# A change to a kernel

A Trainium2 kernel in raw Bass. Each change is traced through the code before it is run; then its result is given, and at the end why.

## The inputs

The reference program's inputs, by name, type and shape:

~~~text
x: float32 [4, 512, 128]
ctx_1024: float32 [4, 154, 128]
mask_Bx1xSxS2_ik1: int32 [4, 1, 512, 154]
L0_attn_Wk: float32 [128, 128]
L0_attn_Wq: float32 [128, 128]
L0_attn_Wv: float32 [128, 128]
L0_xattn_wq: float32 [128, 128]
L0_xattn_bq: float32 [128]
L0_xattn_wk: float32 [128, 128]
L0_xattn_bk: float32 [128]
L0_xattn_wv: float32 [128, 128]
L0_xattn_bv: float32 [128]
L0_xattn_wo: float32 [128, 128]
L0_xattn_bo: float32 [128]
L0_ffn_Wq: float32 [128, 128]
L0_ffn_bq: float32 [128]
L0_ffn_Wk: float32 [128, 128]
L0_ffn_bk: float32 [128]
L0_ffn_Wv: float32 [128, 128]
L0_ffn_bv: float32 [128]
L0_ffn_Wo: float32 [128, 128]
L0_ffn_bo: float32 [128]
L0_ffn_Wg: float32 [128, 8]
L0_ffn_bg: float32 [8]
L0_ffn_W1: float32 [8, 128, 512]
L0_ffn_b1: float32 [8, 512]
L0_ffn_W2: float32 [8, 512, 128]
L0_ffn_b2: float32 [8, 128]
L0_ffn_g1: float32 [128]
L0_ffn_be1: float32 [128]
L0_ffn_g2: float32 [128]
L0_ffn_be2: float32 [128]
~~~

## The kernel

This version passes the check below. Parts that the changes do not touch are left out, as marked.

~~~python
from contextlib import ExitStack
import numpy as np
import concourse.bass as bass
from concourse import mybir
F32 = mybir.dt.float32
F32R = mybir.dt.float32r
BF16 = mybir.dt.bfloat16
I32 = mybir.dt.int32
ALU = mybir.AluOpType
ACT = mybir.ActivationFunctionType
AX = mybir.AxisListType
P = 128
B = 4
S = 512
T = S // P
D = 128
# ... lines 17 to 19 left out
G = H // HG
# ... lines 21 to 23 left out
NE = 8
FF = 512
FC = FF // P
NJ = NE * FC
# ... lines 28 to 32 left out
ROW_XBQ, ROW_XBK, ROW_FBQ, ROW_FBK, ROW_G1, ROW_BE1 = range(NJ, NJ + 6)
NROWS = NJ + 6
COL_FBQR, COL_FBKR = NROWS, NROWS + 1
VEC_XBV, VEC_XBO, VEC_FBV, VEC_FBO, VEC_G2, VEC_BE2 = range(6)
def shape_constants():
# ... lines 38 to 64 left out
    misc[:, 8:8 + T * NE] = np.tile(NE - np.arange(NE), T)[None, :]
    return dict(eye=eye, tri=tri, sel=sel, rep=rep, rot=rot, cos=cos, sin=sin, misc=misc)
class Own:
    def __init__(self, eng, sem):
        self.eng, self.sem, self.n = eng, sem, 0
    def inc(self, ins):
        self.n += 1
        return ins.then_inc(self.sem, 1)
    def wait(self):
# ... lines 74 to 96 stand in the diff
        if name == label:
            return range(n, n + count)
        n += count
    assert label == "all" and n == NJ, (label, n)
    return range(NJ)
def gap_downs(label):
    js = gap_chunks(label)
    flush = label in MOE_FLUSH or label == "all"
    prior = js.start > 0 and not any(gap_chunks(f).stop == js.start for f in MOE_FLUSH)
    first = js.start - 1 if prior else js.start
    return range(first, js.stop if flush else max(js.stop - 1, first))
# ... lines 108 to 122 stand in the diff
        def sb(name, shape, dt=F32):
            return stack.enter_context(nc.sbuf_tensor(name, shape, dt))
        def sem(name):
            return stack.enter_context(nc.semaphore(name))
# ... lines 127 to 137 left out
        rank = misc[:, 8:8 + T * NE].rearrange("p (t e) -> p t e", t=T)
# ... lines 139 to 143 left out
        wg = sb("wg", [P, NE])
        w1 = sb("w1", [P, NE, FF])
        w2 = sb("w2", [P, NJ, D])
        b2 = sb("b2", [NE, D])
        cols = sb("cols", [P, NROWS + 2])
        vecs = sb("vecs", [P, 6, D])
        bg = sb("bg", [P, NE])
# ... lines 151 to 198 left out
        x2 = sb("x2", [P, T, D])
# ... lines 200 to 202 left out
        gt = sb("gt", [P, 10, T, NE])
        gs = sb("gs", [P, 9, T])
        comb = sb("comb", [P, T, NE])
        combT = sb("combT", [NE, S])
# ... lines 207 to 212 left out
        bank = [banks[:, i, :] for i in range(8)]
        k = {name: sem(name) for name in (
# ... lines 215 to 224 left out
            "x_s1", "x_max", "x_q2_mm", "x_q2_act", "x_q2_dve", "x_s2", "x_exp", "x_st", "x_expt", "x_av", "x_ot",
            "o_turned", "on_ready", "on_turned", "onT_ready", "o_proj", "x2b_ready", "hat3b_ready",
            "f_proj", "f_vp", "f_rope", "f_full", "f_hi", "f_lo", "f_v", "f_st_mm", "f_qst0", "f_st", "f_s1", "f_max",
            "f_q2_mm", "f_q2", "f_s2", "f_exp", "f_av", "f_ot", "f_ot3",
            "g_logits", "g_biased", "g_shift", "g_exp", "g_comb", "g_turned", "combT_ready", "comb_stored", "comb_loaded",
            "h_ready", "h_act", "y_part", "y_scaled", "rT_added", "r_turned", "end_hat", "end_scaled",
            "out_ready", "out_stored", "dve_own",
        )}
        block = stack.enter_context(nc.Block())
        def bc(v):
            return vecs[:, v, :].unsqueeze(1).to_broadcast([P, T, D])
        def blk(hh):
# ... lines 237 to 243 stand in the diff
            first = P if t == 1 else 0
            return bank[A_BANKS[t]][:, first:first + (t + 1) * P]
        def diagonal(hh):
            return kbd[blk(hh), :, hh, :].rearrange("p (b g) k -> p b g k", b=2)
# ... lines 248 to 250 left out
        def _(sp):
# ... lines 252 to 255 left out
            loads = [
# ... lines 257 to 264 left out
                (rows[ROW_B1:NJ, :], w["L0_ffn_b1"].rearrange("e (c p) -> (e c) p", p=P)),
# ... lines 266 to 273 left out
            expert_loads = [
                (w1[:], w["L0_ffn_W1"].rearrange("e d f -> d e f")),
                (w2[:], w["L0_ffn_W2"].rearrange("e (c p) d -> p (e c) d", p=P)),
            ]
            assert len(loads) == N_LOADS
# ... lines 279 to 285 left out
            def load_batch(b):
                if b < B:
                    sp.wait_ge(k["a_done"], b)
                    load_x(b)
                    sp.wait_ge(k["c_turned"], b)
                    load_ctx(b)
                    sp.wait_ge(k["mb_ready"], b)
                    load_mask(b)
            def load_comb(p, e):
                if NE * p + e:
                    sp.wait_ge(k["y_scaled"], NE * p + e)
                sp.dma_start(combB[:], comb_dram[p, e].partition_broadcast(P)).then_inc(k["comb_loaded"], 16)
# ... lines 298 to 300 left out
            for dst, src in loads:
                sp.dma_start(dst, src).then_inc(k["loaded"], 16)
            load_ctx(0)
            load_mask(0)
# ... lines 305 to 318 stand in the diff
        @block.gpsimd
        def _(pool):
            for tile in (kbd, ktail, nm):
                pool.memset(tile[:].bitcast(F32), 0.0).then_inc(k["zeroed"], 1)
# ... lines 323 to 330 left out
            def rstd_of(n, b):
                pool.wait_ge(k[f"ln_var{n}"], b + 1)
                pool.tensor_tensor(rstd[:, n, :], ve[:, n, :], exponent, ALU.pow).then_inc(k[f"ln_rstd{n}"], 1)
            def add_experts(p, label):
                if p < 0:
                    return
                for e in gap_experts(label):
                    if p == B - 1 and e == NE - 1:
                        continue
                    pool.wait_ge(k["y_scaled"], NE * p + e + 1)
                    if e == 0:
                        if p:
                            pool.wait_ge(k["r_turned"], p)
                        pool.tensor_tensor(rT[:], x1T[:, p % 2, :], ys[:], ALU.add).then_inc(k["rT_added"], 1)
                    else:
                        pool.wait_ge(k["rT_added"], NE * p + e)
                        pool.tensor_tensor(rT[:], rT[:], ys[:], ALU.add).then_inc(k["rT_added"], 1)
            def tail(p):
                n = p + 1
                add_experts(p - 1, "ta")
                if n < B:
                    rstd_of(1, n)
                    pool.tensor_tensor(xab[:], xa[:], bc(VEC_XBO), ALU.add).then_inc(k["xab_ready"], 1)
                add_experts(p - 1, "tb")
                add_experts(p - 1, "tc")
                if p >= 0:
                    rstd_of(3, p)
                add_experts(p - 1, "td")
                add_experts(p - 1, "te")
                add_experts(p - 1, "tf")
            def gate_exp(p):
                pool.wait_ge(k["g_shift"], p + 1)
                pool.tensor_tensor(gs[:, 6, :], euler[:], gs[:, 5, :], ALU.pow).then_inc(k["g_exp"], 1)
            def end(p):
                pool.wait_ge(k["end_hat"], T * (p + 1))
# ... lines 366 to 383 stand in the diff
                pool.tensor_tensor(x2b[:, n % 2], x2[:], bc(VEC_BE2), ALU.add).then_inc(k["x2b_ready"], 1)
# ... lines 385 to 391 stand in the diff
            tail(-1)
            for n in range(B):
# ... lines 394 to 401 stand in the diff
        def _(act):
            def gelus(p, label):
                if p < 0:
                    return
                for j in gap_chunks(label):
                    act.wait_ge(k["h_ready"], NJ * p + j + 1)
                    if j >= 2:
                        act.wait_ge(k["y_part"], NJ * p + j - 1)
                    elif p:
                        act.wait_ge(k["y_part"], NJ * p)
                    act.activation(hT[:, j % 2, :], bank[h_bank(j)], ACT.Gelu,
                                   bias=cols[:, ROW_B1 + j:ROW_B1 + j + 1]).then_inc(k["h_act"], 1)
# ... lines 414 to 421 left out
            def a_probs_turned(n):
                if n:
                    act.wait_ge(k["f_av"], T * G * n)
                for t in range(T):
                    act.wait_ge(k["a_turned"], T * n + max(t, 1) + 1)
                    act.activation(pTa[:, t, 0:(t + 1) * P], a_scores(t), ACT.Copy).then_inc(k["a_probsT"], 1)
            def tail(p):
# ... lines 429 to 433 left out
                gelus(p - 1, "ta")
                gelus(p - 1, "tb")
                if after:
                    act.wait_ge(k["on_turned"], 2 * p + 2)
                    act.activation(onT[:], bank[4], ACT.Copy).then_inc(k["onT_ready"], 1)
                if ahead:
                    act.wait_ge(k["c_turned"], n + 1)
                    act.activation(ctxT[:], bank[0][:, 0:KC], ACT.Copy).then_inc(k["ctxT_ready"], 1)
                    act.wait_ge(k["m_turned"], n + 1)
                    act.activation(mT[:], bank[2].bitcast(BF16)[:, 0:S], ACT.Copy).then_inc(k["mT_ready"], 1)
                    act.activation(mTt[0:KT0, :], bank[2].bitcast(BF16)[0:KT0, S:2 * S], ACT.Copy).then_inc(k["mT_ready"], 1)
                gelus(p - 1, "tc")
# ... lines 446 to 449 left out
                gelus(p - 1, "td")
                if ahead:
# ... lines 452 to 456 left out
                    act.activation(hatT[:], bank[4], ACT.Copy).then_inc(k["ln_T1"], 1)
                gelus(p - 1, "te")
# ... lines 459 to 465 left out
                gelus(p - 1, "tf")
                if ahead:
                    for g in (0, 2):
                        act.wait_ge(k["x_qst_mm"], G * n + g + 1)
                        act.activation(qst[:, g, :], bank[XQ_BANKS[g]], ACT.Copy).then_inc(k["x_qst"], 1)
            def comb_turned(p):
# ... lines 472 to 488 stand in the diff
                    if g >= 2:
# ... lines 490 to 500 stand in the diff
                act.activation(onT[:], bank[0], ACT.Copy).then_inc(k["onT_ready"], 1)
                gelus(p, "w2")
                gelus(p, "w3")
                act.wait_ge(k["ln_turned2"], n + 1)
                act.activation(hatT[:], bank[0], ACT.Copy).then_inc(k["ln_T2"], 1)
                gelus(p, "w4")
                gelus(p, "w5a")
                act.wait_ge(k["f_full"], 2 * n + 1)
                act.activation(qhi[:], rope_f[:, 0, :], ACT.Copy).then_inc(k["f_hi"], 1)
# ... lines 510 to 518 stand in the diff
                    act.activation(qst[:, g, :], bank[ST_BANKS[2 * g]], ACT.Copy).then_inc(k["f_st"], 1)
                    act.wait_ge(k["f_st_mm"], 2 * (G * b + g) + 2)
                    act.activation(kst[:, g, :], bank[ST_BANKS[2 * g + 1]], ACT.Identity, bias=ones_row).then_inc(k["f_st"], 1)
# ... lines 522 to 529 stand in the diff
                    for c in range(T):
                        for i in range(2):
                            act.wait_ge(k["f_s2"], NEXP * b + (g * T + c) * 2 + i + 1)
                            if g * T + c >= 2:
# ... lines 534 to 538 left out
                        if g and c == 0:
                            act.wait_ge(k["f_av"], T * G * b + g * T)
                            act.activation(ot[:, g - 1, :], bank[3], ACT.Copy).then_inc(k["f_ot"], 1)
            tail(-1)
            for n in range(B):
# ... lines 544 to 549 stand in the diff
        def _(dve):
            own = Own(dve, k["dve_own"])
            dve.wait_ge(k["front_loaded"], 16 * N_FRONT_LOADS)
# ... lines 553 to 574 left out
            def scale_experts(p, label):
                if p < 0:
                    return
                for e in gap_experts(label):
                    dve.wait_ge(k["y_part"], NJ * p + FC * (e + 1))
                    dve.wait_ge(k["comb_loaded"], 16 * (NE * p + e + 1))
                    if p or e:
                        dve.wait_ge(k["rT_added"], NE * p + e)
                    dve.tensor_tensor(ys[:], bank[Y_BANK], combB[:], ALU.mult).then_inc(k["y_scaled"], 1)
# ... lines 584 to 608 left out
            def tail(p):
# ... lines 610 to 617 left out
                scale_experts(p - 1, "ta")
# ... lines 619 to 635 left out
                scale_experts(p - 1, "tb")
                scale_experts(p - 1, "tc")
# ... lines 638 to 668 left out
                scale_experts(p - 1, "td")
                scale_experts(p - 1, "te")
# ... lines 671 to 674 left out
                scale_experts(p - 1, "tf")
# ... lines 676 to 679 left out
                if after:
                    gate_step(p, 0)
            def per_token(i):
                return gs[:, i, :].unsqueeze(2).to_broadcast([P, T, NE])
            def gate_step(p, i):
                flat = lambda j: gt[:, j]
                if i == 0:
                    dve.wait_ge(k["g_logits"], p + 1)
                    dve.tensor_tensor(flat(2), bank[3][:, 0:T * NE].rearrange("p (t e) -> p t e", e=NE),
                                      bg[:].unsqueeze(1).to_broadcast([P, T, NE]), ALU.add).then_inc(k["g_biased"], 1)
                    return
                own.wait()
                if i == 1:
                    dve.wait_ge(k["g_biased"], p + 1)
                    own.inc(dve.reduce_max(gs[:, 1, :], flat(2), AX.X))
                elif i == 2:
                    own.inc(dve.tensor_tensor(flat(3), flat(2), per_token(1), ALU.is_equal))
                elif i == 3:
                    own.inc(dve.tensor_tensor(flat(5), flat(3), rank, ALU.mult))
                elif i == 4:
                    own.inc(dve.reduce_max(gs[:, 2, :], flat(5), AX.X))
                elif i == 5:
                    own.inc(dve.tensor_tensor(flat(4), flat(5), per_token(2), ALU.is_equal))
                elif i == 6:
                    own.inc(dve.scalar_tensor_tensor(flat(8), flat(4), NEG, flat(2), ALU.mult, ALU.add))
                elif i == 7:
                    own.inc(dve.reduce_max(gs[:, 3, :], flat(8), AX.X))
                elif i == 8:
                    dve.tensor_tensor(gs[:, 5, :], gs[:, 3, :], gs[:, 1, :], ALU.subtract).then_inc(k["g_shift"], 1)
                    own.inc(dve.tensor_tensor(flat(6), flat(8), per_token(3), ALU.is_equal))
                elif i == 9:
                    own.inc(dve.tensor_tensor(flat(9), flat(6), rank, ALU.mult))
                elif i == 10:
                    own.inc(dve.reduce_max(gs[:, 4, :], flat(9), AX.X))
                elif i == 11:
                    own.inc(dve.tensor_tensor(flat(7), flat(9), per_token(4), ALU.is_equal))
                elif i == 12:
                    dve.wait_ge(k["g_exp"], p + 1)
                    own.inc(dve.tensor_scalar(gs[:, 0, :], gs[:, 6, :], 1.0, None, ALU.add))
                elif i == 13:
                    own.inc(dve.reciprocal(gs[:, 7, :], gs[:, 0, :]))
                elif i == 14:
                    own.inc(dve.tensor_tensor(gs[:, 8, :], gs[:, 6, :], gs[:, 7, :], ALU.mult))
                    own.inc(dve.tensor_tensor(flat(0), flat(4), per_token(7), ALU.mult))
                elif i == 15:
                    own.inc(dve.tensor_tensor(flat(1), flat(7), per_token(8), ALU.mult))
                else:
                    dve.tensor_tensor(comb[:], flat(0), flat(1), ALU.add).then_inc(k["g_comb"], 1)
            def end_step(p, i):
                rows_in = bank[Y_BANK].rearrange("p (t d) -> p t d", t=T)
                if i == 0:
                    dve.wait_ge(k["r_turned"], p + 1)
                    ln_stats(4, rows_in)
                elif i == 1:
                    ln_moments(4)
                else:
# ... lines 736 to 762 stand in the diff
                dve.wait_ge(k["x_kbd_dve"], 2 * (n + 1))
# ... lines 764 to 780 stand in the diff
                scale_experts(p, "w1")
                scale_experts(p, "w2")
                dve.wait_ge(k["xab_ready"], n + 1)
                dve.wait_ge(k["o_proj"], 2 * n + 1)
                own.inc(dve.tensor_tensor(x2[:].rearrange("p t d -> p (t d)"), bank[4],
                                          xab[:].rearrange("p t d -> p (t d)"), ALU.add))
                own.wait()
                ln_stats(2, x2)
                ln_moments(2)
                scale_experts(p, "w3")
                ln_rows(2, n, x2, hat3, k["ln_hat2"])
                scale_experts(p, "w4")
# ... lines 793 to 802 left out
                scale_experts(p, "w5a")
                scale_experts(p, "w5b")
                for i, hi, lo in ((0, qhi, qlo), (1, khi, klo)):
                    dve.wait_ge(k["f_hi"], 2 * n + i + 1)
                    dve.tensor_tensor(lo[:], rope_f[:, i, :], hi[:], ALU.subtract).then_inc(k["f_lo"], 1)
# ... lines 808 to 813 stand in the diff
                        dve.wait_ge(k["f_s1"], H * T * b + (g * T + t) * HG + hh + 1)
                        dve.tensor_reduce(nm[:, t, g, BLK * hh:BLK * hh + 1], bank[s1_bank(g, t, hh)],
# ... lines 816 to 821 stand in the diff
                dve.tensor_tensor(vf[:].rearrange("p t h c -> p (t h) c")[:, :, 0:DH],
                                  bank[3].rearrange("p (n d) -> p n d", d=DH),
                                  vecs[:, VEC_FBV, :].unsqueeze(1).to_broadcast([P, T, D]).rearrange("p t (h d) -> p t h d", d=DH),
# ... lines 825 to 859 left out
            mask_bias(0)
            tail(-1)
            for n in range(B):
# ... lines 863 to 875 stand in the diff
            end_step(B - 1, 2)
            dve.wait_ge(k["end_hat"], T * B)
            dve.tensor_tensor(outb[:], outb[:], bc(VEC_G2), ALU.mult).then_inc(k["end_scaled"], 1)
# ... lines 879 to 882 left out
        def _(pe):
            pe.wait_ge(k["front_loaded"], 16 * N_FRONT_LOADS)
            def keep_warm(n, i):
                for _ in range(n):
                    pe.matmul(bank[i], eye_r[:], sel_r[:, 0].rearrange("p g q -> p (g q)"), start=True, stop=True)
# ... lines 888 to 898 stand in the diff
            def down(p, j):
                e, c = divmod(j, FC)
                if c == 0:
                    if e:
                        pe.wait_ge(k["y_scaled"], NE * p + e)
                    elif p:
                        pe.wait_ge(k["end_hat"], T * p)
                pe.wait_ge(k["h_act"], NJ * p + j + 1)
                pe.matmul(bank[Y_BANK], w2[:, FC * e + c, :], hT[:, j % 2, :], start=(c == 0),
                          stop=(c == FC - 1)).then_inc(k["y_part"], 1)
            def experts(p, label):
                if p < 0:
                    keep_warm(4 * len(gap_chunks(label)), H_BANKS[0])
                    return
                downs = gap_downs(label)
                for j in gap_chunks(label):
                    up(p, j)
                    if j - 1 in downs:
                        down(p, j - 1)
                if downs and (label in MOE_FLUSH or label == "all"):
                    down(p, downs[-1])
# ... lines 920 to 1007 left out
            def gate_logits(p):
                pe.wait_ge(k["ln_T3"], p + 1)
                for t in range(T):
                    ins = pe.matmul(bank[3][:, t * NE:(t + 1) * NE], x1T[:, p % 2, t * P:(t + 1) * P], wg[:], start=True, stop=True)
                ins.then_inc(k["g_logits"], 1)
            def turn_comb(p, i):
                pe.wait_ge(k["g_comb"], p + 1)
                for t in range(T):
                    ins = pe.transpose(bank[i][0:NE, t * P:(t + 1) * P], comb[:, t, :], eye[:])
                ins.then_inc(k["g_turned"], 1)
            def end_rows(p):
                tokens = lambda t: slice(t * P, (t + 1) * P)
                if p < B - 1:
                    pe.wait_ge(k["rT_added"], NE * (p + 1))
                    for t in range(T):
                        pe.matmul(bank[Y_BANK][:, tokens(t)], rT[:, tokens(t)], eye[:], start=(t == 0),
                                  stop=False, skip_group_check=True)
                    for t in range(T):
                        ins = pe.matmul(bank[Y_BANK][:, tokens(t)], combT[:, tokens(t)], b2[:], start=False,
                                        stop=True, skip_group_check=True)
                else:
                    pe.wait_ge(k["y_scaled"], NE * (p + 1))
                    for t in range(T):
                        pe.matmul(bank[Y_BANK][:, tokens(t)], combT[:, tokens(t)], b2[:], start=(t == 0),
                                  stop=False, skip_group_check=True)
                    for t in range(T):
                        pe.matmul(bank[Y_BANK][:, tokens(t)], ys[:, tokens(t)], eye[:], start=False,
                                  stop=False, skip_group_check=True)
                    pe.wait_ge(k["rT_added"], NE * (p + 1) - 1)
                    for t in range(T):
                        ins = pe.matmul(bank[Y_BANK][:, tokens(t)], rT[:, tokens(t)], eye[:], start=False,
                                        stop=True, skip_group_check=True)
                ins.then_inc(k["r_turned"], 1)
            def tail(p):
# ... lines 1042 to 1047 left out
                experts(p - 1, "ta")
# ... lines 1049 to 1060 left out
                experts(p - 1, "tb")
# ... lines 1062 to 1066 left out
                experts(p - 1, "tc")
# ... lines 1068 to 1071 left out
                experts(p - 1, "td")
# ... lines 1073 to 1075 left out
                experts(p - 1, "te")
# ... lines 1077 to 1080 left out
                if after:
                    turn_rows(3, p, on, 3)
                experts(p - 1, "tf")
                if ahead:
# ... lines 1085 to 1107 stand in the diff
                    for h, i in enumerate((a, c)):
# ... lines 1109 to 1124 stand in the diff
                    ins.then_inc(k["x_q2_mm"], 1)
                def x_sums(g):
# ... lines 1127 to 1133 stand in the diff
                                  stop=False, skip_group_check=True)
                    pe.matmul(acc, vxt[:, g, :], pxt[:, g % 2, :], start=False, stop=True,
                              skip_group_check=True).then_inc(k["x_av"], 1)
                for g in range(G):
                    for i in range(2):
# ... lines 1139 to 1152 stand in the diff
                        ins.then_inc(k["x_s2"], 1)
                    if g:
# ... lines 1155 to 1165 stand in the diff
                for t in range(T):
                    turn_heads(t, X_HEAD_BANKS[t])
                experts(p, "w1")
                turn_normalised(n, 0, 0)
                experts(p, "w2")
                project_heads(n, 0, wx[:, 3, :], 4)
                experts(p, "w3")
                turn_rows(2, n, hat3, 0)
                experts(p, "w4")
                pe.wait_ge(k["ln_T2"], n + 1)
                for i in range(2):
                    pe.matmul(bank[1 + 2 * i], wf[:, i, :], hatT[:], start=True, stop=True).then_inc(k["f_proj"], 1)
# ... lines 1178 to 1187 stand in the diff
                if i % 2:
                    ins.then_inc(k["f_st_mm"], 1)
            def self_attention(b):
                def wait_slot(c):
# ... lines 1192 to 1199 left out
                    wait_slot(RING_ORDER.index((g, t, hh)))
                    pe.matmul(bank[s1_bank(g, t, hh)], qst[blk(hh), g, t * P:(t + 1) * P], kst[blk(hh), g, :],
                              start=True, stop=True).then_inc(k["f_s1"], 1)
                def q2(g):
# ... lines 1204 to 1209 stand in the diff
                                        stop=(t == T - 1), skip_group_check=True)
                    ins.then_inc(k["f_q2_mm"], 1)
                def s2(g, c, i):
                    m = (g * T + c) * 2 + i
                    if m >= 2:
                        pe.wait_ge(k["f_exp"], NEXP * b + m - 1)
                    if i == 0 and (g < G - 1 or b == B - 1):
                        keep_warm(1, 4)
# ... lines 1218 to 1231 left out
                pe.wait_ge(k["f_st"], (2 * G - 1) * b + 1)
                pe.wait_ge(k["f_qst0"], b + 1)
                for t in range(T):
                    for i in range(2):
# ... lines 1236 to 1257 stand in the diff
                        ga, ta = divmod((g + 1) * T + c + 1, T)
                        for i in range(2):
                            if i and g * T + c == 0:
                                pe.wait_ge(k["f_st"], (2 * G - 1) * (b + 1))
# ... lines 1262 to 1267 left out
                            if ga < G:
                                s1(ga, ta, 2 * i)
                                s1(ga, ta, 2 * i + 1)
# ... lines 1271 to 1278 left out
                        if g == G - 1 and b + 1 < B:
# ... lines 1280 to 1282 left out
                            elif c == 1:
                                front_keys_queries(b + 1)
                            elif c == 2:
# ... lines 1286 to 1299 left out
            ins.then_inc(k["rot_cols"], 1)
            pe.wait_ge(k["setup_done"], 1)
            tail(-1)
            for n in range(B):
# ... lines 1304 to 1314 stand in the diff
    "L0_ffn_bk", "L0_ffn_Wv", "L0_ffn_bv", "L0_ffn_Wo", "L0_ffn_bo", "L0_ffn_Wg", "L0_ffn_bg", "L0_ffn_W1",
    "L0_ffn_b1", "L0_ffn_W2", "L0_ffn_b2", "L0_ffn_g1", "L0_ffn_be1", "L0_ffn_g2", "L0_ffn_be2",
]
def kernel(**inputs):
# ... lines 1319 to 1332 left out
    comb = nc.dram_tensor("gate_weights", (B, NE, S), F32, kind="Internal").ap()
# ... lines 1334 to 1337 left out
~~~

## The check

Each version is built for the chip and then run in the instruction-level simulator with its race detector on. The run must end, and the outputs must be finite and agree with the reference within bounds. A version can fail by a data race, a semaphore race, a deadlock, NaN or inf, wrong values, a read of memory that it has not written, or a refusal by the build. The simulator fills memory that was never written with NaN and refuses most reads of bytes that still belong to an earlier tile. The race detector takes semaphore waits and drains, with what follows from them, as order. Queue order serves between TensorE's matmuls and transposes, except in the row-tile case below; on another engine it does not order a compute instruction's write after an earlier compute instruction's read, whatever the distance. It also counts as data races, when nothing orders them, two engines on one PSUM bank and 32-partition quadrant, reads included; two matmuls from different row tiles of one tiling mode into one bank and quadrant; and two Pool instructions in which different Q7 cores both read or both write the same 16 partitions, the cores being counted from each operand's start partition. A wait on an engine's compute instruction covers its earlier compute instructions. Most reads of SBUF or PSUM bytes last written under another tensor's name are refused, padding included.

## Change 1, to the kernel above

~~~diff
--- before.py
+++ after.py
@@ -74,23 +74,25 @@
         if self.n:
             self.eng.wait_ge(self.sem, self.n)
 H_BANKS, Y_BANK = (6, 5), 7
-SINGLE_BANK = 4
 NEXP = 2 * G * T
 PAIRS = ((0, 1), (4, 5), (2, 3))
 UNITS = [(t, g) for t in range(T) for g in range(G)]
-COMB_POS = 12
 RING = 3
 RING_ORDER = [(0, t, hh) for t in range(T) for hh in range(HG)]
 for _g in range(G):
     _next = [(_g + 1, t, hh) for t in range(T) for hh in range(HG) if _g + 1 < G]
     RING_ORDER += _next[:2] + [(_g,)] + _next[2:]
-ST_BANKS = (3, 4, 5, 6, 7, 4, 5, 6)
+ST_BANKS = (3, 4, 5, 3, 4, 5, 6, 7)
 N_FRONT_LOADS = 6
 N_LOADS = 16 + 6 + 7
-MOE_GAPS = (("x0", 0), ("x1", 1), ("x2", 1), ("x3", 1), ("xq", 1),
-            ("w0", 1), ("w1", 1), ("w2", 2), ("w3", 4), ("w4", 2), ("w5a", 2), ("w5b", 2), ("w6", 2),
-            ("ta", 1), ("tb", 2), ("tc", 2), ("td", 3), ("te", 2), ("tf", 2))
-MOE_FLUSH = ("w6", "tf")
+MOE_GAPS = (("w0", 2), ("w1", 2), ("w2", 2), ("w3", 3), ("w4", 2), ("w5a", 2), ("w5b", 2), ("w6", 1), ("w7", 0),
+            ("o0", 1), ("o1", 1), ("o2", 1), ("o3", 1),
+            ("ta", 1), ("tb", 2), ("tc", 2), ("td", 2), ("te", 1), ("tf", 0),
+            ("x0", 1), ("x1", 1), ("x2", 1), ("x3", 1), ("xq", 0))
+MOE_FLUSH = ("w7", "o3", "xq")
+X_GAPS = ("x0", "x1", "x2", "x3", "xq")
+X_GAP_AT = {3: "x0", 7: "x1", 11: "x2", 15: "x3"}
+ONE_H_BANK = ("o0", "o1", "o2", "o3", "x0", "x1", "x2", "x3")
 def gap_chunks(label):
     n = 0
     for name, count in MOE_GAPS:
@@ -108,15 +110,18 @@
 def gap_experts(label):
     return [j // FC for j in gap_downs(label) if j % FC == FC - 1]
 def h_bank(j):
-    return H_BANKS[0] if j < SINGLE_BANK else H_BANKS[j % 2]
+    for label in ONE_H_BANK:
+        if j in gap_chunks(label):
+            return H_BANKS[0]
+    return H_BANKS[j % 2]
+def h_free(j):
+    return max([i + 1 for i in range(j) if h_bank(i) == h_bank(j)], default=0)
+EXPERTS_BEFORE_F = gap_chunks("o3").stop // FC
+assert EXPERTS_BEFORE_F * FC == gap_chunks("o3").stop
 def s1_bank(g, t, hh):
     return RING_ORDER.index((g, t, hh)) % RING
 def q2_bank(g):
     return RING_ORDER.index((g,)) % RING
-def unit_pos(u):
-    return u + (u >= COMB_POS)
-def units_done_at(pos):
-    return min(len(UNITS), pos + 1 - (pos >= COMB_POS))
 def build(nc, x, ctx_in, mask, w, consts, comb_dram, out):
     stack = ExitStack()
     with stack:
@@ -237,7 +242,7 @@
             return slice(BLK * hh, BLK * (hh + 1))
         A_BANKS = (1, 1, 2, 0)
         XQ_BANKS = (1, 2, 4, 5)
-        XQ2_BANKS = (2, 3, 0, 1)
+        XQ2_BANKS = (4, 5, 2, 3)
         X_SUM_BANKS = (3, 3, 3, 0)
         X_HEAD_BANKS = (4, 1, 2, 3)
         def a_scores(t):
@@ -305,14 +310,15 @@
             for dst, src in expert_loads:
                 sp.dma_start(dst, src).then_inc(k["experts_loaded"], 16)
             load_batch(1)
+            load_batch(2)
             for p in range(B):
                 sp.wait_ge(k["combT_ready"], p + 1)
                 sp.dma_start(comb_dram[p], combT[:]).then_inc(k["comb_stored"], 16)
                 sp.wait_ge(k["comb_stored"], 16 * (p + 1))
-                load_comb(p, 0)
-                load_batch(p + 2)
-                for e in range(1, NE):
+                for e in range(NE):
                     load_comb(p, e)
+                    if e == EXPERTS_BEFORE_F:
+                        load_batch(p + 3)
                 sp.wait_ge(k["out_ready"], p + 1)
                 sp.dma_start(out[p].rearrange("(t p) d -> p t d", p=P), outb[:]).then_inc(k["out_stored"], 16)
             sp.wait_ge(k["out_stored"], 16 * B)
@@ -366,18 +372,19 @@
                 pool.tensor_tensor(outb[:], outb[:], bc(VEC_G2), ALU.mult).then_inc(k["end_scaled"], 1)
                 pool.wait_ge(k["end_scaled"], p + 1)
                 pool.tensor_tensor(outb[:], outb[:], x2b[:, p % 2], ALU.add).then_inc(k["out_ready"], 1)
+            def finish(p):
+                rstd_of(4, p)
+                end(p)
             def cross(n):
                 p = n - 1
-                if p >= 1:
-                    rstd_of(4, p - 1)
+                for label in X_GAPS:
+                    add_experts(p - 1, label)
+                if n + 1 < B:
+                    rstd_of(0, n + 1)
                 if p >= 0:
                     gate_exp(p)
                 if p >= 1:
-                    end(p - 1)
-                for label in ("x0", "x1", "x2", "x3", "xq"):
-                    add_experts(p, label)
-                if n + 1 < B:
-                    rstd_of(0, n + 1)
+                    finish(p - 1)
                 for label in ("w0", "w1", "w2"):
                     add_experts(p, label)
                 rstd_of(2, n)
@@ -385,7 +392,7 @@
                 add_experts(p, "w3")
                 pool.wait_ge(k["ln_turned2"], n + 1)
                 pool.tensor_tensor(hat3[:], hat3[:], bc(VEC_FBO), ALU.add).then_inc(k["hat3b_ready"], 1)
-                for label in ("w4", "w5a", "w5b", "w6"):
+                for label in ("w4", "w5a", "w5b", "w6", "w7", "o0", "o1", "o2", "o3"):
                     add_experts(p, label)
             rstd_of(0, 0)
             pool.wait_ge(k["loaded"], 16 * N_LOADS)
@@ -394,8 +401,9 @@
                 cross(n)
                 tail(n)
             gate_exp(B - 1)
-            rstd_of(4, B - 2)
-            end(B - 2)
+            for label in X_GAPS:
+                add_experts(B - 2, label)
+            finish(B - 2)
             add_experts(B - 1, "all")
             rstd_of(4, B - 1)
         @block.scalar
@@ -472,17 +480,11 @@
                 act.wait_ge(k["g_turned"], p + 1)
                 if p:
                     act.wait_ge(k["comb_stored"], 16 * p)
-                bnk = PAIRS[COMB_POS % 3][0] if p < B - 1 else 0
-                act.activation(combT[:], bank[bnk][0:NE, :], ACT.Copy).then_inc(k["combT_ready"], 1)
+                act.activation(combT[:], bank[H_BANKS[0]][0:NE, :], ACT.Copy).then_inc(k["combT_ready"], 1)
             def cross(n):
                 p = n - 1
-                gelus(p, "x0")
-                gelus(p, "x1")
-                gelus(p, "x2")
-                if p >= 0:
-                    comb_turned(p)
-                gelus(p, "x3")
-                gelus(p, "xq")
+                for label in X_GAPS:
+                    gelus(p - 1, label)
                 act.wait_ge(k["x_q2_mm"], G * n + 1)
                 act.activation(q2st[:, 0, :], bank[XQ2_BANKS[0]], ACT.Copy).then_inc(k["x_q2_act"], 1)
                 for g in range(G):
@@ -490,11 +492,13 @@
                         act.wait_ge(k["x_av"], G * n + g - 1)
                     for i in range(2):
                         act.wait_ge(k["x_s2"], 2 * G * n + 2 * g + i + 1)
-                        a = PAIRS[1 - i][0]
+                        a = PAIRS[i][0]
                         act.activation(px[:, g % 2, 2 * i:2 * i + 2, :], banks[:, a:a + 2, :], ACT.Exp,
                                        scale=SCALE_H).then_inc(k["x_exp"], 1)
                     act.wait_ge(k["x_st"], G * n + g + 1)
                     act.activation(pxt[:, g % 2, :], bank[2], ACT.Exp, scale=SCALE_H).then_inc(k["x_expt"], 1)
+                if p >= 0:
+                    comb_turned(p)
                 gelus(p, "w0")
                 gelus(p, "w1")
                 act.wait_ge(k["on_turned"], 2 * n + 1)
@@ -510,9 +514,9 @@
                 gelus(p, "w5b")
                 act.wait_ge(k["f_full"], 2 * n + 2)
                 act.activation(khi[:], rope_f[:, 1, :], ACT.Copy).then_inc(k["f_hi"], 1)
+                gelus(p, "w6")
                 act.wait_ge(k["f_st_mm"], 2 * G * n + 2)
                 act.activation(kst[:, 0, :], bank[ST_BANKS[1]], ACT.Identity, bias=ones_row).then_inc(k["f_st"], 1)
-                gelus(p, "w6")
             def self_attention(b):
                 def copy_stacks(g):
                     act.wait_ge(k["f_st_mm"], 2 * (G * b + g) + 1)
@@ -522,8 +526,12 @@
                 def copy_q2(g):
                     act.wait_ge(k["f_q2_mm"], G * b + g + 1)
                     act.activation(q2st[:, g, :], bank[q2_bank(g)], ACT.Copy).then_inc(k["f_q2"], 1)
+                gelus(b - 1, "o0")
+                gelus(b - 1, "o1")
                 copy_stacks(1)
                 copy_stacks(2)
+                gelus(b - 1, "o2")
+                gelus(b - 1, "o3")
                 copy_q2(0)
                 copy_stacks(3)
                 for g in range(G):
@@ -544,6 +552,8 @@
                 cross(n)
                 self_attention(n)
                 tail(n)
+            for label in X_GAPS:
+                gelus(B - 2, label)
             comb_turned(B - 1)
             gelus(B - 1, "all")
         @block.vector
@@ -736,27 +746,18 @@
                     if p:
                         dve.wait_ge(k["out_stored"], 16 * p)
                     ln_rows(4, p, rows_in, outb, k["end_hat"])
-            GATE_STEPS = ((1,), (2, 3), (4, 5), (6,), (7, 8), (9, 10), (11,), (12, 13), (14,), (15, 16))
-            END_STEPS = {0: 0, 1: 1, 3: 2}
             def cross(n):
                 p = n - 1
                 for u, (t, g) in enumerate(UNITS):
-                    pos = unit_pos(u)
-                    a = PAIRS[pos % 3][0]
+                    a = PAIRS[u % 3][0]
                     dve.wait_ge(k["x_s1"], len(UNITS) * n + u + 1)
                     dve.tensor_reduce(
                         nm[:, t, g, :].rearrange("p (b h c) -> p b h c", b=2, h=2)[:, :, :, 0],
                         banks[:, a:a + 2, 0:2 * KC].rearrange("p b (h k) -> p b h k", h=2),
                         AX.X, ALU.max, negate=True).then_inc(k["x_max"], 1)
-                    if p >= 1 and u in END_STEPS:
-                        end_step(p - 1, END_STEPS[u])
-                    if p >= 0 and u < len(GATE_STEPS):
-                        for i in GATE_STEPS[u]:
-                            gate_step(p, i)
-                    for label, at in (("x0", 4), ("x1", 8), ("x2", 12)):
-                        if u == at:
-                            scale_experts(p, label)
-                for g in (2, 3, 1):
+                    if u in X_GAP_AT:
+                        scale_experts(p - 1, X_GAP_AT[u])
+                for g in range(1, G):
                     dve.wait_ge(k["x_q2_mm"], G * n + g + 1)
                     dve.tensor_copy(q2st[:, g, :], bank[XQ2_BANKS[g]]).then_inc(k["x_q2_dve"], 1)
                 dve.wait_ge(k["x_kbd_act"], 2 * (n + 1))
@@ -764,17 +765,21 @@
                 for hh in range(HG):
                     dve.tensor_copy(ktail[blk(hh), :, BLK * hh:BLK * hh + KT0],
                                     kbd[blk(hh), :, hh, P:KC]).then_inc(k["x_ktail"], 1)
-                scale_experts(p, "x3")
-                scale_experts(p, "xq")
+                scale_experts(p - 1, "xq")
                 if n + 1 < B:
                     dve.wait_ge(k["x_loaded"], 16 * (n + 2))
                     ln_stats(0, xin)
                     ln_moments(0)
                 for g in range(G):
+                    if p >= 0:
+                        for i in ((1, 2, 3, 4, 5), (6, 7, 8, 9, 10, 11), (12, 13, 14, 15, 16), ())[g]:
+                            gate_step(p, i)
                     dve.wait_ge(k["x_av"], G * n + g + 1)
                     dve.tensor_copy(ot[:, g, :], bank[X_SUM_BANKS[g]]).then_inc(k["x_ot"], 1)
                     if g == 0 and n + 1 < B:
                         ln_rows(0, n + 1, xin, hat1, k["ln_hat0"])
+                    if g and p >= 1:
+                        end_step(p - 1, g - 1)
                 scale_experts(p, "w0")
                 for t in range(T):
                     normalise_heads(t, n, 0, X_HEAD_BANKS[t])
@@ -808,6 +813,7 @@
                 dve.wait_ge(k["f_st_mm"], 2 * G * n + 1)
                 dve.tensor_copy(qst[:, 0, :], bank[ST_BANKS[0]]).then_inc(k["f_qst0"], 1)
                 scale_experts(p, "w6")
+                scale_experts(p, "w7")
             def self_attention(b):
                 def row_maxima(g, t):
                     for hh in range(HG):
@@ -816,6 +822,8 @@
                                           AX.X, ALU.max, negate=True).then_inc(k["f_max"], 1)
                 for t in range(T):
                     row_maxima(0, t)
+                for label in ("o0", "o1", "o2", "o3"):
+                    scale_experts(b - 1, label)
                 row_maxima(1, 0)
                 row_maxima(1, 1)
                 dve.wait_ge(k["f_vp"], b + 1)
@@ -863,13 +871,12 @@
                 cross(n)
                 self_attention(n)
                 tail(n)
-            end_step(B - 2, 0)
-            for i in range(1, 9):
+            for i in range(1, 17):
                 gate_step(B - 1, i)
-            end_step(B - 2, 1)
-            end_step(B - 2, 2)
-            for i in range(9, 17):
-                gate_step(B - 1, i)
+            for label in X_GAPS:
+                scale_experts(B - 2, label)
+            for i in range(3):
+                end_step(B - 2, i)
             scale_experts(B - 1, "all")
             end_step(B - 1, 0)
             end_step(B - 1, 1)
@@ -888,11 +895,12 @@
             def up(p, j):
                 e, c = divmod(j, FC)
                 if j:
-                    pe.wait_ge(k["h_act"], NJ * p + (j if j <= SINGLE_BANK else j - 1))
+                    pe.wait_ge(k["h_act"], NJ * p + h_free(j))
                 else:
                     if p:
                         pe.wait_ge(k["h_act"], NJ * p)
                     pe.wait_ge(k["ln_T3"], p + 1)
+                    pe.wait_ge(k["combT_ready"], p + 1)
                     pe.wait_ge(k["experts_loaded"], 32)
                 pe.matmul(bank[h_bank(j)], w1[:, e, c * P:(c + 1) * P], x1T[:, p % 2, :], start=True,
                           stop=True).then_inc(k["h_ready"], 1)
@@ -1085,23 +1093,15 @@
                     x_query_stacks(n)
                 if after:
                     gate_logits(p)
-                if p >= 1:
-                    end_rows(p - 1)
             def cross(n):
                 p = n - 1
                 pe.wait_ge(k["x_qst"], G * (n + 1))
                 for u, (t, g) in enumerate(UNITS):
-                    pos = unit_pos(u)
-                    a, c = PAIRS[pos % 3]
+                    a, c = PAIRS[u % 3]
                     if u == 2 and p >= 0:
                         pe.wait_ge(k["g_biased"], p + 1)
-                    if pos >= 3:
-                        pe.wait_ge(k["x_max"], len(UNITS) * n + units_done_at(pos - 3))
-                    if pos == COMB_POS + 3 and p >= 0:
-                        pe.wait_ge(k["combT_ready"], p + 1)
-                    if pos == COMB_POS + 1 and p >= 0:
-                        pe.wait_ge(k["x_max"], len(UNITS) * n + units_done_at(COMB_POS - 3))
-                        turn_comb(p, PAIRS[COMB_POS % 3][0])
+                    if u >= 3:
+                        pe.wait_ge(k["x_max"], len(UNITS) * n + u - 2)
                     for i in (a, c):
                         pe.matmul(bank[i][:, 0:2 * KC], eye_b[:], mb[:, t, :].unsqueeze(1).to_broadcast([P, 2, KC]),
                                   start=True, stop=False, skip_group_check=True)
@@ -1109,16 +1109,15 @@
                         ins = pe.matmul(bank[i][:, 0:2 * KC], qst[:, g, t * P:(t + 1) * P], kbd[:, g, 2 * h:2 * h + 2, :],
                                         start=False, stop=True, skip_group_check=True)
                     ins.then_inc(k["x_s1"], 1)
-                    for label, at in (("x0", 3), ("x1", 7), ("x2", 11), ("x3", 15)):
-                        if u == at:
-                            experts(p, label)
+                    if u in X_GAP_AT:
+                        experts(p - 1, X_GAP_AT[u])
                 for g in range(G):
                     if g % 2 == 0:
                         pe.wait_ge(k["x_max"], len(UNITS) * n + (14, 15)[g // 2])
                     pe.matmul(bank[XQ2_BANKS[g]], eye_r[:], qst[:, g, :], start=True, stop=False, skip_group_check=True)
-                experts(p, "xq")
+                experts(p - 1, "xq")
                 pe.wait_ge(k["x_max"], len(UNITS) * (n + 1))
-                for g in (0, 2, 3, 1):
+                for g in range(G):
                     for t in range(T):
                         ins = pe.matmul(bank[XQ2_BANKS[g]][:, t * P:(t + 1) * P], nm[:, t, g, :], eye_r[:], start=False,
                                         stop=(t == T - 1), skip_group_check=True)
@@ -1127,7 +1126,9 @@
                     pe.wait_ge(k["x_exp"], 2 * (G * n + g + 1))
                     pe.wait_ge(k["x_expt"], G * n + g + 1)
                     acc = bank[X_SUM_BANKS[g]]
-                    if 0 < g < G - 1:
+                    if g == 0:
+                        pe.wait_ge(k["x_q2_dve"], 3 * n + 3)
+                    elif g < G - 1:
                         pe.wait_ge(k["x_ot"], G * n + g)
                     for hh in range(HG):
                         pe.matmul(acc[blk(hh), :], vx[:, HG * g + hh, :], px[:, g % 2, hh, :], start=True,
@@ -1139,14 +1140,14 @@
                         if g:
                             pe.wait_ge(k["x_exp"], 2 * (G * n + g - 1) + i + 1)
                         elif i:
-                            pe.wait_ge(k["x_q2_dve"], 3 * n + 2)
-                        pair = PAIRS[1 - i]
+                            pe.wait_ge(k["x_q2_dve"], 3 * n + 1)
+                        pair = PAIRS[i]
                         for q in range(2):
                             pe.matmul(bank[pair[q]], eye_b[:], mT[:], start=True, stop=False, skip_group_check=True)
                         if g == 0:
                             pe.wait_ge(k["x_q2_act"], n + 1)
-                        elif g == 1:
-                            pe.wait_ge(k["x_q2_dve"], 3 * n + 3)
+                        else:
+                            pe.wait_ge(k["x_q2_dve"], 3 * n + g)
                         for q in range(2):
                             ins = pe.matmul(bank[pair[q]], kbd[:, g, 2 * i + q, 0:P], q2st[:, g, :], start=False,
                                             stop=True, skip_group_check=True)
@@ -1155,11 +1156,16 @@
                         pe.wait_ge(k["x_expt"], G * n + g)
                     else:
                         pe.wait_ge(k["x_ktail"], HG * (n + 1))
+                        pe.wait_ge(k["x_q2_dve"], 3 * n + 2)
                     pe.matmul(bank[2], rep_b[0:BLK, :], mTt[:], start=True, stop=False, skip_group_check=True)
                     pe.matmul(bank[2], ktail[:, g, :], q2st[:, g, :], start=False, stop=True,
                               skip_group_check=True).then_inc(k["x_st"], 1)
                     if g:
                         x_sums(g - 1)
+                    if g == 1 and p >= 1:
+                        end_rows(p - 1)
+                if p >= 0:
+                    turn_comb(p, H_BANKS[0])
                 x_sums(G - 1)
                 experts(p, "w0")
                 pe.wait_ge(k["x_ot"], G * (n + 1))
@@ -1178,10 +1184,11 @@
                     pe.matmul(bank[2 + 2 * i], wfr[:, i, :], hatT[:], start=True, stop=True).then_inc(k["f_proj"], 1)
                 experts(p, "w5a")
                 experts(p, "w5b")
+                experts(p, "w6")
                 pe.wait_ge(k["f_lo"], 2 * n + 2)
                 for i in range(4):
                     stack_part(n, 0, i)
-                experts(p, "w6")
+                experts(p, "w7")
             def stack_part(b, g, i):
                 ins = pe.matmul(bank[ST_BANKS[2 * g + i // 2]], sel_r[:, i, g, :], (qhi, qlo, khi, klo)[i][:],
                                 start=(i % 2 == 0), stop=(i % 2 == 1))
@@ -1204,6 +1211,7 @@
                     wait_slot(RING_ORDER.index((g,)))
                     pe.wait_ge(k["f_max"], H * T * b + (g + 1) * H)
                     dst = bank[q2_bank(g)]
+                    keep_warm(1, q2_bank(g))
                     pe.matmul(dst, eye_r[:], qst[:, g, :], start=True, stop=False, skip_group_check=True)
                     for t in range(T):
                         ins = pe.matmul(dst[:, t * P:(t + 1) * P], nm[:, t, g, :], eye_r[:], start=False,
@@ -1236,22 +1244,23 @@
                         s1(0, t, 2 * i)
                         s1(0, t, 2 * i + 1)
                         if t in (1, 2):
-                            if t == 2 and i == 0 and b:
-                                pe.wait_ge(k["y_scaled"], NE * (b - 1) + EXPERTS_BEFORE_F)
+                            if t == 2:
+                                pe.wait_ge(k["f_st"], (2 * G - 1) * b + i + 1)
                             stack_part(b, t, 2 * i)
                             stack_part(b, t, 2 * i + 1)
-                            keep_warm(1, 3)
                         else:
-                            keep_warm(3, 3)
+                            experts(b - 1, ("o0", "o1", "o2", "o3")[i + 2 * (t == 3)])
                 pe.wait_ge(k["f_st"], (2 * G - 1) * b + 3)
                 s1(1, 0, 0)
                 s1(1, 0, 1)
                 q2(0)
                 s1(1, 0, 2)
                 s1(1, 0, 3)
+                if b:
+                    pe.wait_ge(k["y_scaled"], NE * (b - 1) + EXPERTS_BEFORE_F)
                 for i in range(4):
                     stack_part(b, 3, i)
-                pe.wait_ge(k["f_st"], (2 * G - 1) * b + 6)
+                pe.wait_ge(k["f_st"], (2 * G - 1) * b + 5)
                 for g in range(G):
                     pe.wait_ge(k["f_q2"], G * b + g + 1)
                     for c in range(T):
@@ -1304,11 +1313,12 @@
                 cross(n)
                 self_attention(n)
                 tail(n)
-            turn_comb(B - 1, 0)
+            for label in X_GAPS:
+                experts(B - 2, label)
+            end_rows(B - 2)
+            turn_comb(B - 1, H_BANKS[0])
             experts(B - 1, "all")
             end_rows(B - 1)
-EXPERTS_BEFORE_F = gap_chunks("w6").stop // FC
-assert EXPERTS_BEFORE_F * FC == gap_chunks("w6").stop
 _WEIGHTS = [
     "L0_attn_Wk", "L0_attn_Wq", "L0_attn_Wv", "L0_xattn_wq", "L0_xattn_bq", "L0_xattn_wk", "L0_xattn_bk",
     "L0_xattn_wv", "L0_xattn_bv", "L0_xattn_wo", "L0_xattn_bo", "L0_ffn_Wq", "L0_ffn_bq", "L0_ffn_Wk",
~~~

### Trace

1. Diff, in order.
- Constants: ST_BANKS becomes (3,4,5,3,4,5,6,7). MOE_GAPS has a new order, with w7=0, o0..o3, tf=0 and xq=0. MOE_FLUSH is ("w7","o3","xq"). X_GAPS, X_GAP_AT and ONE_H_BANK are new.
- `h_bank`, `h_free`, EXPERTS_BEFORE_F: which of banks 6/5 holds each chunk, and the wait before reusing it.
- XQ2_BANKS becomes (4,5,2,3).
- SP: `load_batch(2)` moves early, and `load_batch(p + 3)` sits at e == 5.
- Pool: x gaps take batch p-1, followed by `gate_exp` and `finish`.
- ACT: `comb_turned` reads bank 6 after the exps, pairs swap, and the o gaps are added.
- DVE: gate and end steps move into the g loop, with new scale calls.
- PE: unit banks lose COMB_POS, `h_free` waits and a combT_ready wait appear, x_q2_dve waits change, `turn_comb` and `end_rows` move, f_st waits change, and `keep_warm(1, q2_bank(g))` is added.
- Tail of the kernel: x gaps of B-2, then the last batch.

2. Chunk ranges. FC = 4 and NJ = 32. w0 0..1, w1 2..3, w2 4..5, w3 6..8, w4 9..10, w5a 11..12, w5b 13..14, w6 15, w7 range(16,16), o0..o3 16..19, ta 20, tb 21..22, tc 23..24, td 25..26, te 27, tf empty, x0..x3 28..31, xq range(32,32). The total is 32, so the "all" assertion holds. EXPERTS_BEFORE_F = 20/4 = 5, and its assertion holds.

3. Are all 32 downs issued? `prior = js.start > 0 and not any(gap_chunks(f).stop == js.start for f in MOE_FLUSH)`. Chunks and downs by label: w0 gives range(0,1), w1 (1,3), w2 (3,5), w3 (5,8), w4 (8,10), w5a (10,12), w5b (12,14), w6 (14,15). For w7, js = range(16,16), so js.start = 16. The loop over MOE_FLUSH includes w7 itself, and gap_chunks("w7").stop is 16. So `prior` is False, first = 16, and the range is (16,16), which is empty. For o0, js.start = 16 again matches w7's stop, so its range is (16,16). Then o1 gives (16,17). Down 15 is in no range.

4. Could `experts` issue it another way? `if j - 1 in downs` needs membership, and `if downs and (label in MOE_FLUSH ...)` sees an empty range for w7. Neither issues it. The other flush labels: o3 has js (19,20), prior True, range (18,20), which is sound. ta gives an empty range and tb (20,22), also sound. xq repeats the w7 case: x3 gives (30,31), xq gives (32,32), so down 31 is missing too. The old table had its zero-count label only at start 0, where `js.start > 0` already ruled out a prior chunk.

5. Scaling uses the same ranges: `[j // FC for j in gap_downs(label) if j % FC == FC - 1]`. With 15 absent, experts 0, 1 and 2 are scaled (downs 3, 7, 11) and expert 3 is not. y_scaled for p = 0 therefore stands at 3 after w7.

6. Trip through batch 0's experts, which start in `cross(1)`. PE issues downs 0..14, so y_part = 15. In `self_attention(1)`, o0 runs `up(0, 16)`: h_bank(16) = 6, and the last earlier chunk in bank 6 is 14, so h_act >= 15 passes. ACT's gelu 16 waits `y_part >= NJ * p + j - 1` = 15, which passes. o1 runs `up(0, 17)` with h_free = 17, which is met, then `down(0, 16)`. There e = 4, c = 0, so `pe.wait_ge(k["y_scaled"], NE * p + e)` asks for 4.

7. Who can raise y_scaled to 4? Only `scale_experts`. The next expert in its lists is 4, from o3 (down 19), and it waits `dve.wait_ge(k["y_part"], NJ * p + FC * (e + 1))` = 20. y_part is 15 and its next increment is the blocked down 16. ACT is stuck as well: gelu 17 waits y_part >= 16. SP's `load_comb(0, 4)` waits y_scaled >= 4. PE, DVE, ACT and SP thus wait on each other, on every schedule.

8. Does something fail earlier, in batch 0's attention or `cross(1)`? Cross banks: unit u uses PAIRS[u%3], so 13 is (4,5), 14 is (2,3) and 15 is (0,1). The q2 writes to banks 4,5 follow x_max >= 14, and those to 2,3 follow 15. This matches.

9. Second-stage scores: g=0, i=0 writes banks 0,1 after `pe.wait_ge(k["x_max"], len(UNITS) * (n + 1))`. i=1 writes 4,5 after x_q2_act (bank 4, waited in i=0) and x_q2_dve 3n+1 (bank 5). Bank 2 follows 3n+2. Bank 3 for the sums follows 3n+3. DVE now copies in order 1,2,3, so 3n+g names the right q2st group. ACT's `PAIRS[i][0]` agrees with PE's `PAIRS[i]`.

10. Stacks: g=1 uses banks 5,3, and bank 3's earlier reader is f_qst0, waited before the t loop. g=2 uses 4,5: `(2 * G - 1) * b + i + 1` is 1 for bank 4 (kst 0 copied) and 2 for bank 5 (qst 1 copied). g=3 uses 6,7, and for batch 0 bank 6 holds only `keep_warm` output from PE itself. f_st +5 covers banks 4,5, and the wait for 7(b+1) precedes i = 1. The exact s2 banks are in left-out lines. The added `keep_warm` in `q2` follows `wait_slot`, and TensorE matmuls complete in program order, as the Trainium skill's TensorE page says of MATMULs.

11. Gate order in `cross(1)`: DVE's g=1 steps raise g_shift, Pool's `gate_exp(0)` follows `rstd_of(0, 2)`, whose variance DVE writes before the g loop, and DVE's g=2 steps wait g_exp. `turn_comb(0, 6)` then waits g_comb, which DVE issues before its x_av wait for g=2. ACT's copy gives combT_ready, which `up(0, 0)` waits. No cycle and no unordered bank access appears here. SP's `load_batch(2)` rests on a_done, c_turned and mb_ready reaching 2. Their increments are partly left out, but none needs combT_ready in the printed lines.

12. Weighing: the cross and self-attention bank changes close on printed waits. The zero-count flush label w7 cancels its own prior chunk, down 15 and the scaling of expert 3 vanish, and PE stops for ever at down(0, 16) in `self_attention(1)`. Down 31 would be the same fault later. The missing down also leaves an unfinished sum, but the run cannot reach an output that shows it. The forecast is a deadlock.

Verdict before the run: it deadlocks (chance of passing: 3 in 100).

### Result

The version deadlocked.

~~~text
DeadlockException: Deadlock detected!
simulate(): machine quiescent with 22 timeline(s) still parked — deadlock:
  core 0 I-118: parked on SemWait { wait: SyncWait { sync_type: semaphore, id: 214, ant_name: Some("y_scaled"), wait_mode: sem_ge_imm, wait_value: Some(4), wait_reg: None }, receive_overhead_ns: 0 }
  core 0 I-2215: parked on SemWait { wait: SyncWait { sync_type: semaphore, id: 193, ant_name: Some("f_s1"), wait_mode: sem_ge_imm, wait_value: Some(69), wait_reg: None }, receive_overhead_ns: 7 }
  core 0 I-248: parked on SemWait { wait: SyncWait { sync_type: semaphore, id: 214, ant_name: Some("y_scaled"), wait_mode: sem_ge_imm, wait_value: Some(5), wait_reg: None }, receive_overhead_ns: 8 }
  core 0 I-4781: parked on SemWait { wait: SyncWait { sync_type: semaphore, id: 214, ant_name: Some("y_scaled"), wait_mode: sem_ge_imm, wait_value: Some(4), wait_reg: None }, receive_overhead_ns: 12 }
[cut]
~~~

## Trying a fix

Step 3 finds it: w7 cancels its own prior chunk, so down 15 vanishes. `y_scaled` 4 is the wait of steps 6 and 7; 5 is Pool's for expert 4, and `f_s1` 69 is DVE's at t = 1. The flush test must skip the label itself, which mends xq too.

~~~diff
--- before.py
+++ after.py
@@ -105,5 +105,5 @@
     js = gap_chunks(label)
     flush = label in MOE_FLUSH or label == "all"
-    prior = js.start > 0 and not any(gap_chunks(f).stop == js.start for f in MOE_FLUSH)
+    prior = js.start > 0 and not any(f != label and gap_chunks(f).stop == js.start for f in MOE_FLUSH)
     first = js.start - 1 if prior else js.start
     return range(first, js.stop if flush else max(js.stop - 1, first))
~~~

w7 now yields range(15,16) and xq range(31,32), while o0 and ta still start clean, so all 32 downs and eight scalings occur once. Down 31 also orders the gelu of chunk 31 before `turn_comb` writes bank 6. The risk is code that never ran: tf no longer flushes, so the gelu of chunk 27 reads bank 5 until some left-out wait precedes `x_query_stacks`. The later batches otherwise close on printed waits, so a pass is likelier. Chance of passing: 82 in 100.

The patched version passed the check.

The pass confirms that the one condition lets all the downs run to the end, in "w7" and in "xq", though neither was tested alone. The patch cures the fault, adds no wait and gives up no part of the change. The doubt about bank 5 before `x_query_stacks` raised no race in this run, but rests on left-out lines. The patched version was not run on a chip.

## Why change 1 failed

The rule comes from the code: a wait for a count needs instructions that raise the semaphore that far, and a flush label must not count itself as an earlier flush. The old table was protected because its flush labels, "w6" and "tf", had chunks, and its only zero-count label, "x0", began at 0. A chip would hang too, since no instruction would raise the semaphore; the Trainium skill's hang page lists unsatisfiable waits as a cause.

The trace in hindsight. The forecast was right. Step 3 decided it, with steps 5 and 6 carrying it to the wait for 4; these hold. Step 7 lists DVE's wait for y_part 20, but DVE was parked earlier, in its row maxima, from the same root. The deadlocked run had got past `up(0, 0)` and its combT_ready wait, which bears out step 11's finding of no cycle there for batch 0. One of the two printed waits for `y_scaled` 4 is SP's in `load_comb(0, 4)`, so SP had also passed the `load_batch(2)` whose increments step 11 left open. The s2 banks of step 10 and part of step 11's increments rest on left-out lines, and the pass of the patched version showed no fault in them. That version also issues down 31, the second fault that step 4 named.

To carry over. When a schedule table gains a zero-count label that must flush a pending item, list the range that each label yields and check that together they cover every item once, then follow a missing item to the semaphore counts that depend on it.
